# A change to a kernel

A Trainium2 kernel in raw Bass. Each change is traced through the code before it is run; then its result is given, and at the end why.

## The inputs

From the reference program:

~~~python
kernel_name = 'mk_adaln_d1_jaxref_r8_6dfbe1'
~~~

The reference program's inputs, by name, type and shape:

~~~text
L0_attn_x: float32 [4, 512, 128]
L0_attn_Wqkv: float32 [384, 128]
L0_attn_bqkv: float32 [384]
L0_attn_gq: float32 [128]
L0_attn_gk: float32 [128]
L0_attn_Wout: float32 [128, 128]
L0_attn_bout: float32 [128]
L0_attn_gout: float32 [128]
L0_ffn_w_router: float32 [8, 128]
L0_ffn_w_gate: float32 [8, 256, 128]
L0_ffn_w_up: float32 [8, 256, 128]
L0_ffn_w_down: float32 [8, 128, 256]
L0_ffn_ln_gamma: float32 [128]
L0_ffn_ln_beta: float32 [128]
L0_c: float32 [4, 128]
L0_wmod: float32 [128, 768]
~~~

## The kernel

This version passes the check below. Parts that the changes do not touch are left out, as marked.

~~~python
import concourse.bass as bass
from concourse import mybir
from contextlib import ExitStack
P = 128
B, L, D = 4, 512, 128
NT = L // P
TOKENS = B * L
TT = TOKENS // P
H, DH = 16, 8
NE, FF, TOPK = 8, 256, 2
FB = FF // P
RMS_EPS = 1.1920929e-07
LIN_EPS = 1e-06
LN_EPS = 1e-05
THETA = 10000.0
REGION = TOKENS + P
DEAD_ROW = NE * REGION
TILES = TOPK * TT + NE - 1
STAGES = 4
RING = 12
Y_RING = 8
GROUP = 4
TAB = -(-TILES // GROUP) * GROUP
REC = D + 2
W_ALL = 2 * FF + FB * D
W_RING = 3
W_POOL = 5
SKIP = 1 << 20
LOW = 32
SEL = LOW + B
C_ID = 0
C_BLK = C_ID + P
C_HEAD = C_BLK + D
C_UP = C_HEAD + H
C_EXP = C_UP + P
C_BASE = C_EXP + NE
C_COS = C_BASE + NE
C_SIN = C_COS + NT * DH
C_ALL = C_SIN + NT * DH
R_SEL = 0
R_TILE = R_SEL + B * P
R_ALL = R_TILE + TAB * NE
V_BQKV, V_BOUT, V_GQ, V_GK, V_GOUT, V_GAMMA, V_BETA, V_ALL = 0, 384, 512, 640, 768, 896, 1024, 1152
W_QKV, W_OUT, W_ROUTER, W_ATT = 0, 3 * D, 4 * D, 4 * D + NE
def adaln_block(nc, x, watt, wexp, wmod, cond, vecs, consts, rows, dests, out):
# ... lines 46 to 50 left out
    ALU = mybir.AluOpType
    ACT = mybir.ActivationFunctionType
    AX = mybir.AxisListType
    sorted_rows = nc.dram_tensor("sorted_rows", [DEAD_ROW + P, REC], F32).ap()
    expert_rows = nc.dram_tensor("expert_rows", [TOPK * TOKENS, D], F32).ap()
# ... lines 56 to 59 left out
    with ctx:
        def sb(name, shape, dt=F32):
            return ctx.enter_context(nc.sbuf_tensor(name, shape, dt))
        def sem(name):
            return ctx.enter_context(nc.semaphore(name))
        x_sb = sb("x_sb", [P, TT, D])
        cst = sb("cst", [P, C_ALL])
        row_sb = sb("row_sb", [SEL, R_ALL])
# ... lines 68 to 70 left out
        bias_in = sb("bias_in", [LOW + 1, 4 * D])
        bias_parts = sb("bias_parts", [LOW + 1, 4 * D], F32R)
        ones_r = sb("ones_r", [LOW + 1, P], F32R)
        watt_sb = sb("watt_sb", [P, W_ATT])
        wq_hi = sb("wq_hi", [P, 3 * D], F32R)
        wq_lo = sb("wq_lo", [P, 3 * D], F32R)
        wmod_sb = sb("wmod_sb", [P, 6 * D])
        cond_sb = sb("cond_sb", [P, B])
        scond = sb("scond", [P, SEL])
        ones16 = sb("ones16", [P, P], BF16)
        up16 = sb("up16", [P, P], BF16)
        neg_half = sb("neg_half", [P, NT])
        half_pair = sb("half_pair", [P, NT, 2])
        rope_c = sb("rope_c", [P, NT, 2 * D])
        rope_s = sb("rope_s", [P, NT, 2 * D])
        mcol = sb("mcol", [P, 2, 2, B])
        mod4 = sb("mod4", [SEL, 4, D])
# ... lines 88 to 91 left out
        sel_r = sb("sel_r", [SEL, B, P], F32R)
# ... lines 93 to 157 left out
        before = sb("before", [1, TAB])
# ... lines 159 to 161 left out
        w_in = sb("w_in", [P, W_RING, W_ALL])
        w_high = sb("w_high", [P, NE, W_ALL], F32R)
# ... lines 164 to 180 left out
        ta_ps, tb_ps, v_ps, n_ps, m_ps, w_ps = [ctx.enter_context(nc.psum_tensor(f"bank{i}", [P, 512], F32)) for i in range(6)]
        qk_ps = ctx.enter_context(nc.psum_tensor("qk_ps", [P, NT, 2, D], F32))
        VK, DEN = 0, 160
        LG, RK, CNT = 0, 64, 128
        xT_bank, g_bank, hT_bank, y_bank = (ta_ps, tb_ps), (v_ps, n_ps), (m_ps, w_ps), (qk_ps[:, 0:2], qk_ps[:, 2:4])
        s = {n: sem(n) for n in (
            "ld_x0 ld_x1 ld_x2 ld_x3 ld_cst ld_gqk ld_vec ld_bias ld_cond ld_mod ld_att ld_rows ld_dest "
            "bias_zero bias_hi bias_ok onesr_ok wq_hi_ok wq_ok scond0 scond_ok sel_r_ok ones_ok up_ok exp_ok rope_ok vone_ok "
            "modcol_ps mcol_ok mod4_ps mod4_ok row_step row_parts_ok modbc_ps modbc_ok beta_ps beta_ok "
            "moments1 ve1_ok rs1_ok nm1_ok z_ok zT_ps hf_ok hT_hi_ok hT_ok qkv_ps v_ok qk_ok ssq_ok msq_ok rqk_ok "
            "ra_ok rot_ok kf_ok qT_ps qfT_ok vk_ps kv_ok res_ps den_ok rden_ok attn_ok aT_ps attnT_ok o_ps o_ok "
            "oss_ok oms_ok ors_ok og_ok x2_ok moments2 ve2_ok rs2_ok nm2_ok z2_ok h2T_ps h2T_ok h2c_ok h2_ok dup_ok "
            "lg_ps choose_step gap_ok tanh_ok sel_ok selsum_ok carry_ok carry16_ok rank_ps "
            "pos_ok posk_ok slot_ok pad_ok pad_dest_ok scat0 scat1 "
            "cnt_ps cnt_ok nt_ok table_step tab_ok pads_out w_hi w_lo w_hi2 w_lo2 "
            "xT_ps xT_hi xT_ok gu_ps gact_ok hid_ok hidT_ps hidT_hi hidT_ok y_ps yrow_ok "
            "xb_ok ysum_ok moments3 ve3_ok rs3_ok nm3_ok z3_ok fin_ok res_ok").split()}
        ld_w = [sem(f"ld_w{q}") for q in range(W_RING)]
        ld_tile = [sem(f"ld_tile{q}") for q in range(RING)]
        y_out = [sem(f"y_out{q}") for q in range(Y_RING)]
        ld_y = [sem(f"ld_y{b}") for b in range(B)]
        stored = sem("stored")
        block = ctx.enter_context(nc.Block())
        ident = cst[:, C_ID:C_ID + P]
        def pipeline(count, stages):
            for n in range(count + max(k for k, _ in stages)):
                for k, stage in stages:
                    if 0 <= n - k < count:
                        stage(n - k)
        def followed(stage, then, item=0):
            def both(b):
                stage(b)
                if b == item:
                    then()
            return both
        def table_values(engine, entries, max_val):
            _, values = nc.values_load_multi_w_load_instructions(
                entries, engines=[engine], min_val=0, max_val=max_val,
                skip_runtime_bounds_check_because="the entries are within this range by the arithmetic that makes them")
            return values
        @block.sync
        def _(sp):
            sp.dma_start(x_sb[:, 0:NT, :], x_v[:, 0:NT, :]).then_inc(s["ld_x0"], 16)
            sp.dma_start(cst[:], consts).then_inc(s["ld_cst"], 16)
            sp.dma_start(gqk[:], vecs[:, V_GQ:V_GQ + 2 * D].to_broadcast([P, 2 * D])).then_inc(s["ld_gqk"], 16)
            sp.dma_start(watt_sb[:], watt).then_inc(s["ld_att"], 16)
            for b in range(1, B):
                sp.dma_start(x_sb[:, b * NT:(b + 1) * NT, :], x_v[:, b * NT:(b + 1) * NT, :]).then_inc(s[f"ld_x{b}"], 16)
            sp.dma_start(dest_sb[:], dests).then_inc(s["ld_dest"], 16)
            for e in range(NE):
                if e >= W_RING:
                    sp.wait_ge(s["w_lo"], e - W_RING + 1)
                sp.dma_start(w_in[:, e % W_RING], wexp[:, e]).then_inc(ld_w[e % W_RING], 16)
            sp.wait_ge(s["pad_dest_ok"], 1)
            sp.dma_start(sorted_rows[DEAD_ROW:DEAD_ROW + P, :], pad[:]).then_inc(s["pads_out"], 16)
            sp.wait_ge(s["cnt_ok"], 1)
            for e in range(NE):
                if e % GROUP == 0:
                    counts = table_values(mybir.EngineType.SP, cnt_i[0:1, e:e + GROUP], TOKENS)
                sp.dma_start(sorted_rows[bass.ds(counts[e % GROUP] + e * REGION, P), :], pad[:]).then_inc(s["pads_out"], 16)
            sp.wait_ge(s["tab_ok"], 1)
            sp.wait_ge(s["pads_out"], 16 * (NE + 1))
            sp.wait_ge(s["scat0"], 16 * NT * TOPK * 2)
            sp.wait_ge(s["scat1"], 16 * NT * TOPK * 2)
            for j in range(TILES):
                q = j % RING
                if j % GROUP == 0:
                    first_rows = table_values(mybir.EngineType.SP, tile_tab[0:1, 1, j:j + GROUP], DEAD_ROW)
                if j >= RING:
                    last = j - RING
                    sp.wait_ge(s["xT_ps"], last + 1)
                    sp.wait_ge(s["hid_ok"], last + 1)
                    sp.wait_ge(y_out[last % Y_RING], 16 * (last // Y_RING + 1))
                sp.dma_start(xt[:, q, :], sorted_rows[bass.ds(first_rows[j % GROUP], P), :]).then_inc(ld_tile[q], 16)
            for q in range(Y_RING):
                sp.wait_ge(y_out[q], 16 * len(range(q, TILES, Y_RING)))
            for b in range(B):
                for k in range(TOPK):
                    sp.dma_start(yk[b][:, k], rows_v[:, k, b * NT:(b + 1) * NT, :]).then_inc(ld_y[b], 16)
            for b in range(B):
                sp.wait_ge(s["res_ok"], b + 1)
                sp.dma_start(out_v[:, b * NT:(b + 1) * NT, :], res[b]).then_inc(stored, 16)
            sp.wait_ge(stored, 16 * B)
        @block.scalar
        def _(act):
            act.dma_start(cond_sb[:], cond).then_inc(s["ld_cond"], 16)
            act.dma_start(wmod_sb[:], wmod).then_inc(s["ld_mod"], 16)
            act.wait_ge(s["bias_zero"], 1)
            for first in (0, LOW):
                act.dma_start(bias_in[first:first + 1, :], vecs[:, V_BQKV:V_BQKV + 4 * D]).then_inc(s["ld_bias"], 16)
            act.dma_start(vec_sb[:], vecs[:, V_GOUT:V_ALL].to_broadcast([SEL, 3 * D])).then_inc(s["ld_vec"], 16)
            act.dma_start(row_sb[:], rows).then_inc(s["ld_rows"], 16)
            act.wait_ge(s["ld_cond"], 16)
            act.wait_ge(s["scond0"], 1)
            nc.scalar.activation(scond[:, 0:B], cond_sb[:], ACT.Silu)
            nc.scalar.activation(scond[:, LOW:LOW + B], cond_sb[:], ACT.Silu).then_inc(s["scond_ok"], 1)
            act.wait_ge(s["ld_att"], 16)
            nc.scalar.copy(wq_hi[:], watt_sb[:, W_QKV:W_QKV + 3 * D]).then_inc(s["wq_hi_ok"], 1)
            act.wait_ge(s["mod4_ps"], 1)
            nc.scalar.copy(mod4[:].rearrange("b r d -> b (r d)"), n_ps[0:SEL, :]).then_inc(s["mod4_ok"], 1)
            def norm(b):
                act.wait_ge(s["nm1_ok"], b + 1)
                if b >= 2:
                    act.wait_ge(s["zT_ps"], b - 1)
                for i in range(NT):
                    last = nc.scalar.activation(z[:, b % 2, i], x_sb[:, b * NT + i, :], ACT.Identity,
                                                bias=nm1[:, b, i:i + 1], scale=rs1[:, b, i:i + 1])
                last.then_inc(s["z_ok"], 1)
            def modulate(b):
                act.wait_ge(s["zT_ps"], b + 1)
                act.wait_ge(s["mcol_ok"], 2)
                if b >= 1:
                    act.wait_ge(s["hT_ok"], b)
# ... lines 294 to 296 left out
                if b >= 2:
                    act.wait_ge(s["qkv_ps"], 2 * (b - 1))
                nc.scalar.copy(hT_hi[:, b % 2], h_f[:]).then_inc(s["hT_hi_ok"], 1)
            def qk_back(half):
                def stage(b):
                    act.wait_ge(s["qkv_ps"], 2 * b + half + 1)
                    if b >= 2:
                        act.wait_ge(s["ra_ok"], 2 * (b - 2) + half + 1)
                        act.wait_ge(s["ssq_ok"], 2 * (b - 2) + half + 1)
                    t = slice(2 * half, 2 * half + 2)
                    nc.scalar.copy(qk_sb[:, b % 2, t], qk_ps[:, t]).then_inc(s["qk_ok"], 1)
                return stage
            def squares(half):
                def stage(b):
                    act.wait_ge(s["qk_ok"], 2 * b + half + 1)
                    if b >= 1:
                        act.wait_ge(s["ssq_ok"], 2 * b)
                    for i in (2 * half, 2 * half + 1):
                        for j in range(2):
                            last = nc.scalar.activation(sq_junk[:, 2 * i + j], qk_sb[:, b % 2, i, j, :], ACT.Square,
                                                        accum_out=ssq[:, b, i, j:j + 1])
                    last.then_inc(s["ssq_ok"], 1)
                return stage
            def v_back(b):
                act.wait_ge(s["qkv_ps"], 2 * b + 2)
                act.wait_ge(s["vone_ok"], 1)
                if b >= 2:
                    act.wait_ge(s["vk_ps"], b - 1)
                nc.scalar.copy(v_sb[:, b % 2, :, 0:D], v_ps[:].rearrange("p (t d) -> p t d", d=D)).then_inc(s["v_ok"], 1)
            def keys(b):
# ... lines 327 to 332 left out
                last.then_inc(s["kf_ok"], 1)
            def queries(b):
                act.wait_ge(s["qT_ps"], b + 1)
                if b >= 2:
                    act.wait_ge(s["res_ps"], b - 1)
                nc.scalar.activation(qfT[:, b % 2], ta_ps[:], ACT.Relu).then_inc(s["qfT_ok"], 1)
            def attn_back(b):
                act.wait_ge(s["aT_ps"], b + 1)
                if b >= 2:
                    act.wait_ge(s["o_ps"], b - 1)
                nc.scalar.copy(attnT[:, b % 2], tb_ps[:]).then_inc(s["attnT_ok"], 1)
            def out_back(b):
                act.wait_ge(s["o_ps"], b + 1)
                if b >= 2:
                    act.wait_ge(s["og_ok"], b - 1)
                nc.scalar.copy(o_sb[:, b % 2].rearrange("p t d -> p (t d)"), n_ps[:]).then_inc(s["o_ok"], 1)
            def out_squares(b):
                act.wait_ge(s["o_ok"], b + 1)
                if b >= 1:
                    act.wait_ge(s["oss_ok"], b)
                for i in range(NT):
                    last = nc.scalar.activation(o_junk[:, i], o_sb[:, b % 2, i], ACT.Square, accum_out=oss[:, b, i:i + 1])
                last.then_inc(s["oss_ok"], 1)
            def norm2(b):
                act.wait_ge(s["nm2_ok"], b + 1)
                if b >= 2:
# ... lines 359 to 363 left out
                last.then_inc(s["z2_ok"], 1)
            def modulate2(b):
                act.wait_ge(s["h2T_ps"], b + 1)
                if b >= 2:
                    act.wait_ge(s["lg_ps"], b - 1)
                nc.scalar.activation(h2T[:, b % 2], tb_ps[:], ACT.Identity, bias=mcol[:, 1, 0, b:b + 1],
                                     scale=mcol[:, 1, 1, b:b + 1]).then_inc(s["h2T_ok"], 1)
            def repeat_row(b):
                act.wait_ge(s["h2_ok"], b + 1)
                nc.scalar.copy(rec[:, b % 2, :, 1, 0:D], rec[:, b % 2, :, 0, 0:D]).then_inc(s["dup_ok"], 1)
            def router_tanh(b):
                act.wait_ge(s["gap_ok"], 2 * b + 2)
                nc.scalar.activation(tanh_gap[:], gap[:], ACT.Tanh, scale=0.5).then_inc(s["tanh_ok"], 1)
            def modulation_rows():
                for b, ps in enumerate((w_ps, n_ps, tb_ps, m_ps)):
                    act.wait_ge(s["modbc_ps"], b + 1)
                    nc.scalar.copy(mod_bc[:, b], ps[:].rearrange("p (r d) -> p r d", d=D)).then_inc(s["modbc_ok"], 1)
            pipeline(B, [(4, attn_back), (2, norm), (3, v_back), (5, repeat_row), (3, keys), (4, out_back), (4, out_squares),
                         (3, queries), (5, router_tanh), (2, followed(modulate, modulation_rows)), (2, qk_back(0)),
                         (2, squares(0)), (4, norm2), (2, qk_back(1)), (4, modulate2), (2, squares(1))])
            for e in range(W_POOL, NE):
                act.wait_ge(ld_w[e % W_RING], 16 * (e // W_RING + 1))
                nc.scalar.copy(w_high[:, e], w_in[:, e % W_RING]).then_inc(s["w_hi2"], 1)
            act.wait_ge(s["beta_ps"], 1)
            nc.scalar.copy(beta_bc[:].rearrange("p b d -> p (b d)"), tb_ps[:]).then_inc(s["beta_ok"], 1)
            def x_high(j):
                act.wait_ge(s["xT_ps"], j + 1)
                if j >= 2:
                    act.wait_ge(s["gu_ps"], j - 1)
                nc.scalar.copy(xT[:, j % 2, 0, :], xT_bank[j % 2][:, 0:P]).then_inc(s["xT_hi"], 1)
            def gate(j):
                act.wait_ge(s["gu_ps"], j + 1)
                if j >= 2:
                    act.wait_ge(s["hid_ok"], j - 1)
                nc.scalar.activation(gact[:, j % 2, :], g_bank[j % 2][:, 0:FF], ACT.Silu).then_inc(s["gact_ok"], 1)
            def hid_high(j):
                act.wait_ge(s["hidT_ps"], j + 1)
                if j >= 2:
                    act.wait_ge(s["y_ps"], j - 1)
                nc.scalar.copy(hidT[:, j % 2, 0, :], hT_bank[j % 2][:, 0:FF]).then_inc(s["hidT_hi"], 1)
            def y_back(j):
                act.wait_ge(s["y_ps"], j + 1)
                if j >= Y_RING:
                    act.wait_ge(y_out[j % Y_RING], 16 * (j // Y_RING))
                nc.scalar.copy(yrow[:, j % Y_RING, :], y_bank[j % 2][:, 0, 0]).then_inc(s["yrow_ok"], 1)
            pipeline(TILES, [(STAGES, y_back), (0, x_high), (1, gate), (2, hid_high)])
            for b in range(B):
# ... lines 411 to 419 left out
        def _(pool):
            g = nc.gpsimd
            g.memset(bias_in[:], 0.0).then_inc(s["bias_zero"], 1)
            g.memset(scond[:], 0.0).then_inc(s["scond0"], 1)
            g.memset(neg_half[:], -0.5).then_inc(s["exp_ok"], 1)
            g.memset(half_pair[:, :, 0:1], 0.5).then_inc(s["exp_ok"], 1)
            g.memset(half_pair[:, :, 1:2], -0.5).then_inc(s["exp_ok"], 1)
            g.memset(v_sb[:, :, :, D:D + 1], 1.0).then_inc(s["vone_ok"], 1)
            g.memset(pad[:], 0.0).then_inc(s["pad_ok"], 1)
            pool.wait_ge(s["pad_ok"], 1)
            g.memset(pad[:, D + 1:D + 2].bitcast(I32), SKIP).then_inc(s["pad_dest_ok"], 1)
            pool.wait_ge(s["exp_ok"], 3)
            def scale_and_shift(b, ve, rs, nm, ve_ok, rs_ok, nm_ok):
                pool.wait_ge(ve_ok, b + 1)
                g.tensor_tensor(rs[:, b], ve[:, b], neg_half[:], ALU.pow).then_inc(rs_ok, 1)
                pool.wait_ge(rs_ok, b + 1)
                g.tensor_tensor(nm[:, b], nm[:, b], rs[:, b], ALU.mult).then_inc(nm_ok, 1)
            def norm_scale(b):
                scale_and_shift(b, ve1, rs1, nm1, s["ve1_ok"], s["rs1_ok"], s["nm1_ok"])
            def norm2_scale(b):
                scale_and_shift(b, ve2, rs2, nm2, s["ve2_ok"], s["rs2_ok"], s["nm2_ok"])
            def qk_scale(b):
                pool.wait_ge(s["ssq_ok"], 2 * b + 2)
                g.tensor_scalar(msq[:, b], ssq[:, b], 1.0 / D, RMS_EPS, ALU.mult, ALU.add).then_inc(s["msq_ok"], 1)
                pool.wait_ge(s["msq_ok"], b + 1)
                g.tensor_tensor(rqk[:, b], msq[:, b], half_pair[:], ALU.pow).then_inc(s["rqk_ok"], 1)
            def out_scale(b):
                pool.wait_ge(s["oss_ok"], b + 1)
                g.tensor_scalar(oms[:, b], oss[:, b], 1.0 / D, RMS_EPS, ALU.mult, ALU.add).then_inc(s["oms_ok"], 1)
                pool.wait_ge(s["oms_ok"], b + 1)
                g.tensor_tensor(ors[:, b], oms[:, b], neg_half[:], ALU.pow).then_inc(s["ors_ok"], 1)
            def scatter(i, k):
                def stage(b):
                    pool.wait_ge(s["slot_ok"], b + 1)
                    pool.wait_ge(s["dup_ok"], b + 1)
                    g.indirect_dma_start(
                        out=sorted_rows, out_offset=bass.IndirectOffsetOnAxis(ap=slot[:, b % 2, i, k:k + 1], axis=0),
                        in_=rec[:, b % 2, i, k, :], in_offset=None).then_inc(s[f"scat{b % 2}"], 16)
                return stage
            pool.wait_ge(s["ld_gqk"], 16)
            pool.wait_ge(s["ld_cst"], 16)
            heads = lambda ap: ap.rearrange("p (m e) -> p m e", e=DH)
            gains = heads(gqk[:])
            pairs = lambda ap: ap.rearrange("p m (c two) -> p m c two", two=2)
            for i in range(NT):
                cos = cst[:, C_COS + i * DH:C_COS + (i + 1) * DH].unsqueeze(1).to_broadcast([P, 2 * H, DH])
                g.tensor_tensor(heads(rope_c[:, i]), gains, cos, ALU.mult).then_inc(s["rope_ok"], 1)
            norm_scale(0)
            for i in range(NT):
                sin = pairs(cst[:, C_SIN + i * DH:C_SIN + (i + 1) * DH].unsqueeze(1).to_broadcast([P, 2 * H, DH]))
                for c in range(2):
                    g.tensor_tensor(pairs(heads(rope_s[:, i]))[:, :, :, c], pairs(gains)[:, :, :, 1 - c], sin[:, :, :, c],
                                    ALU.mult).then_inc(s["rope_ok"], 1)
            def split_weights(e):
                pool.wait_ge(ld_w[e % W_RING], 16 * (e // W_RING + 1))
                g.tensor_copy(w_high[:, e], w_in[:, e % W_RING]).then_inc(s["w_hi"], 1)
                pool.wait_ge(s["w_hi"], e + 1)
                g.tensor_tensor(w_low[:, e], w_in[:, e % W_RING], w_high[:, e].bitcast(F32), ALU.subtract).then_inc(s["w_lo"], 1)
            def norm_scale_later(b):
                if b > 0:
                    norm_scale(b)
            def scatters(tiles):
                return [(5 if n >= 2 else 4, scatter(n // TOPK, n % TOPK)) for n in tiles]
            def split(first, count):
                return lambda: [split_weights(e) for e in range(first, first + count)]
            pipeline(B, scatters(range(2, 7)) + [(2, followed(qk_scale, split(2, 2)))] + scatters([7])
                     + [(3, followed(out_scale, split(4, 1))), (0, followed(norm_scale_later, split(0, 2), 1))]
                     + scatters([0, 1]) + [(3, norm2_scale)])
            for j in range(TILES):
                q = j % RING
                pool.wait_ge(s["yrow_ok"], j + 1)
                g.indirect_dma_start(
                    out=expert_rows, out_offset=bass.IndirectOffsetOnAxis(ap=xt[:, q, D + 1:D + 2].bitcast(U32), axis=0),
# ... lines 493 to 497 left out
        def _(dve):
# ... lines 499 to 510 left out
            def all_stats(b):
                dve.wait_ge(s[f"ld_x{b}"], 16)
                layer_stats(b, lambda i: x_sb[:, b * NT + i, :], st1, mv1, nm1, ve1, s["moments1"], s["ve1_ok"])
            def first_stats():
                all_stats(0)
            def stats(b):
                if b > 0:
                    all_stats(b)
            def stats2(b):
                dve.wait_ge(s["x2_ok"], b + 1)
                layer_stats(b, lambda i: x_sb[:, b * NT + i, :], st2, mv2, nm2, ve2, s["moments2"], s["ve2_ok"])
            def low_part(b):
                dve.wait_ge(s["hT_hi_ok"], b + 1)
                if b >= 2:
                    dve.wait_ge(s["qkv_ps"], 2 * (b - 1))
                v.tensor_tensor(hT_lo[:, b % 2], h_f[:], hT_hi[:, b % 2].bitcast(F32), ALU.subtract).then_inc(s["hT_ok"], 1)
            def rotate(half):
                def stage(b):
                    t = slice(2 * half, 2 * half + 2)
                    n = 2 * b + half + 1
                    flat = lambda ap: ap.rearrange("p t q d -> p (t q d)")
                    pairs = lambda ap: ap.rearrange("p (m two) -> p m two", two=2)
                    r_a, r_b, qk = flat(ra[:, b % 2, t]), flat(rb[:, t]), flat(qk_sb[:, b % 2, t])
                    rc, rs = (rope[:, t].rearrange("p t d -> p (t d)") for rope in (rope_c, rope_s))
                    dve.wait_ge(s["qk_ok"], n)
                    dve.wait_ge(s["rope_ok"], 3 * NT)
                    if b >= 2:
                        dve.wait_ge(s["kf_ok"], b - 1)
                        dve.wait_ge(s["qT_ps"], b - 1)
                    v.tensor_tensor(r_a, qk, rc, ALU.mult)
                    v.tensor_tensor(pairs(r_b)[:, :, 0], pairs(qk)[:, :, 1], pairs(rs)[:, :, 0], ALU.mult)
                    v.tensor_tensor(pairs(r_b)[:, :, 1], pairs(qk)[:, :, 0], pairs(rs)[:, :, 1], ALU.mult).then_inc(s["ra_ok"], 1)
                    dve.wait_ge(s["ra_ok"], n)
                    v.tensor_tensor(r_a, r_a, r_b, ALU.add).then_inc(s["rot_ok"], 1)
                return stage
            def summary(b):
                dve.wait_ge(s["vk_ps"], b + 1)
                if b >= 2:
                    dve.wait_ge(s["res_ps"], b - 1)
                v.tensor_tensor(kv[:, b % 2, 0:D], m_ps[:, VK:VK + D], cst[:, C_BLK:C_BLK + D], ALU.mult)
                v.tensor_scalar(kv[:, b % 2, D:D + H], cst[:, C_HEAD:C_HEAD + H], m_ps[:, VK + D:VK + D + 1], None,
                                ALU.mult).then_inc(s["kv_ok"], 1)
# ... lines 553 to 567 left out
            def gate_out(b):
                dve.wait_ge(s["o_ok"], b + 1)
                dve.wait_ge(s["modbc_ok"], B)
                v.tensor_tensor(og[:], o_sb[:, b % 2],
                                mod_bc[:, b, 0:1].to_broadcast([P, NT, D]), ALU.mult).then_inc(s["og_ok"], 1)
# ... lines 573 to 588 left out
            def choose(b):
# ... lines 590 to 601 left out
                v.tensor_tensor(gap[:, :, 0], top[:, :, 0], top[:, :, 1], ALU.subtract).then_inc(s["gap_ok"], 1)
                v.tensor_tensor(gap[:, :, 1], top[:, :, 1], top[:, :, 0], ALU.subtract).then_inc(s["gap_ok"], 1)
                dve.wait_ge(s["choose_step"], 5 * b + 3)
                v.tensor_copy(topf[:], topi[:, :, 0:TOPK]).then_inc(s["choose_step"], 1)
# ... lines 606 to 614 left out
                v.tensor_tensor(sel16[:], onehot[:, :, 0], onehot[:, :, 1], ALU.add).then_inc(s["sel_ok"], 1)
            def place(b):
                dve.wait_ge(s["rank_ps"], b + 1)
                v.tensor_tensor(pos[:], w_ps[:, RK:RK + NT * NE].rearrange("p (t e) -> p t e", e=NE),
# ... lines 619 to 639 left out
            dve.wait_ge(s["ones_ok"], 1)
            v.tensor_copy(ones_r[:], ones16[0:LOW + 1]).then_inc(s["onesr_ok"], 1)
            v.memset(carry[:], 0.0).then_inc(s["carry_ok"], 1)
            v.memset(carry16[:], 0.0).then_inc(s["carry16_ok"], 1)
            v.memset(nt_one[:], 1.0).then_inc(s["ones_ok"], 1)
            first_stats()
            dve.wait_ge(s["modcol_ps"], 1)
            cols = m_ps[:, 0:4 * B].rearrange("p (n c b) -> p n c b", n=2, c=2)
            v.tensor_copy(mcol[:, :, 0], cols[:, :, 0]).then_inc(s["mcol_ok"], 1)
            v.tensor_scalar_add(mcol[:, :, 1], cols[:, :, 1], 1.0).then_inc(s["mcol_ok"], 1)
            dve.wait_ge(s["wq_hi_ok"], 1)
            v.tensor_tensor(wq_lo[:], watt_sb[:, W_QKV:W_QKV + 3 * D], wq_hi[:].bitcast(F32), ALU.subtract).then_inc(s["wq_ok"], 1)
            dve.wait_ge(s["ld_bias"], 32)
            v.tensor_copy(bias_parts[:], bias_in[:]).then_inc(s["bias_hi"], 1)
            dve.wait_ge(s["bias_hi"], 1)
            v.tensor_tensor(bias_parts[LOW:LOW + 1], bias_in[LOW:LOW + 1], bias_parts[LOW:LOW + 1].bitcast(F32),
                            ALU.subtract).then_inc(s["bias_ok"], 1)
            dve.wait_ge(s["ld_rows"], 16)
            v.tensor_copy(sel_r[:].rearrange("r b p -> r (b p)"), row_sb[:, R_SEL:R_SEL + B * P]).then_inc(s["sel_r_ok"], 1)
            def modulation_rows():
                dve.wait_ge(s["mod4_ok"], 1)
                gates = mod4[:, 0:4:3]
                v.tensor_scalar(mod_sgn[:], gates, 0.0, 0.5, ALU.is_ge, ALU.subtract).then_inc(s["row_step"], 1)
                v.scalar_tensor_tensor(out=mod_mag[:], in0=gates, scalar=-1.0, in1=gates, op0=ALU.mult,
                                       op1=ALU.max).then_inc(s["row_step"], 1)
                v.tensor_scalar_add(mod_row[:, 1], mod4[:, 2], 1.0)
                v.tensor_copy(mod_row[:, 2], mod4[:, 1])
                dve.wait_ge(s["row_step"], 2)
                v.tensor_scalar(mod_mag[:], mod_mag[:], 0.25, 2.0, ALU.max, ALU.mult).then_inc(s["row_step"], 1)
                dve.wait_ge(s["row_step"], 3)
                v.tensor_tensor(mod_mag[:], mod_sgn[:], mod_mag[:], ALU.mult).then_inc(s["row_step"], 1)
                dve.wait_ge(s["row_step"], 4)
                dve.wait_ge(s["ld_vec"], 16)
                v.tensor_tensor(mod_row[:, 0], mod_mag[:, 0], vec_sb[:, 0:D], ALU.mult)
                v.tensor_tensor(mod_row[:, 3:5], mod_mag[:, 1:2].to_broadcast([SEL, 2, D]),
                                vec_sb[:, D:3 * D].rearrange("b (r d) -> b r d", d=D), ALU.mult).then_inc(s["row_step"], 1)
                dve.wait_ge(s["row_step"], 5)
                v.tensor_copy(row_parts[:], mod_row[:]).then_inc(s["row_step"], 1)
                dve.wait_ge(s["row_step"], 6)
                v.tensor_tensor(row_parts[LOW:SEL], mod_row[LOW:SEL], row_parts[LOW:SEL].bitcast(F32),
                                ALU.subtract).then_inc(s["row_parts_ok"], 1)
                v.tensor_copy(up16[:], cst[:, C_UP:C_UP + P]).then_inc(s["up_ok"], 1)
            modulation_rows()
            pipeline(B, [(5, place), (3, summary), (4, residual), (2, low_part), (4, stats2), (0, stats), (3, divide),
                         (2, rotate(0)), (2, rotate(1)), (4, record_rows), (4, choose), (3, gate_out)])
            dve.wait_ge(s["cnt_ps"], 1)
            v.tensor_copy(cnt_i[:], w_ps[0:1, CNT:CNT + NE]).then_inc(s["cnt_ok"], 1)
            v.tensor_scalar_add(cnt_p[:], w_ps[0:1, CNT:CNT + NE], float(P - 1)).then_inc(s["nt_ok"], 1)
            dve.wait_ge(s["nt_ok"], 1)
            v.tensor_single_scalar(nt_i[:], cnt_p[:], 7, ALU.arith_shift_right).then_inc(s["nt_ok"], 1)
            dve.wait_ge(s["nt_ok"], 2)
            v.tensor_copy(nt_f[:], nt_i[:]).then_inc(s["nt_ok"], 1)
            dve.wait_ge(s["nt_ok"], 3)
            v.tensor_tensor_scan(nt_cum[:], nt_one[:], nt_f[:], 0.0, ALU.mult, ALU.add).then_inc(s["nt_ok"], 1)
            dve.wait_ge(s["nt_ok"], 4)
            tiles = row_sb[0:1, R_TILE:R_TILE + TAB * NE].rearrange("p (j e) -> p j e", e=NE)
            v.tensor_tensor(past[:], tiles, nt_cum[:].unsqueeze(1).to_broadcast([1, TAB, NE]), ALU.is_ge).then_inc(s["table_step"], 1)
            dve.wait_ge(s["table_step"], 1)
            v.tensor_tensor(pastn[:], past[:], nt_f[:].unsqueeze(1).to_broadcast([1, TAB, NE]), ALU.mult).then_inc(s["table_step"], 1)
            v.tensor_reduce(ex_f[:], past[:], AX.X, ALU.add).then_inc(s["table_step"], 1)
            dve.wait_ge(s["table_step"], 2)
            v.tensor_reduce(before[:], pastn[:], AX.X, ALU.add).then_inc(s["table_step"], 1)
            dve.wait_ge(s["table_step"], 3)
            v.tensor_scalar(tile_tab[:, 0], ex_f[:], float(NE - 1), None, ALU.min)
            v.tensor_scalar(row_f[:], ex_f[:], float(REGION), None, ALU.mult).then_inc(s["table_step"], 1)
            dve.wait_ge(s["table_step"], 4)
            v.tensor_tensor(ahead[:], tiles[:, :, 0], before[:], ALU.subtract).then_inc(s["table_step"], 1)
            dve.wait_ge(s["table_step"], 6)
            dve.wait_ge(s["table_step"], 5)
            v.scalar_tensor_tensor(out=row_f[:], in0=ahead[:], scalar=float(P), in1=row_f[:], op0=ALU.mult,
                                   op1=ALU.add).then_inc(s["table_step"], 1)
            dve.wait_ge(s["table_step"], 7)
            v.tensor_scalar(tile_tab[:, 1], row_f[:], float(DEAD_ROW), None, ALU.min).then_inc(s["tab_ok"], 1)
            for n, e in enumerate(range(W_POOL, NE)):
                dve.wait_ge(s["w_hi2"], n + 1)
                v.tensor_tensor(w_low[:, e], w_in[:, e % W_RING], w_high[:, e].bitcast(F32), ALU.subtract).then_inc(s["w_lo2"], 1)
            dve.wait_ge(s["beta_ok"], 1)
            for b in range(B):
                rows_b = x_sb[:, b * NT:(b + 1) * NT, :]
                last = v.tensor_tensor(rows_b, rows_b, beta_bc[:, b:b + 1].to_broadcast([P, NT, D]), ALU.add)
            last.then_inc(s["xb_ok"], 1)
            def x_low(j):
                dve.wait_ge(s["xT_hi"], j + 1)
                v.tensor_tensor(xT[:, j % 2, 1, :], xT_bank[j % 2][:, 0:P], xT[:, j % 2, 0, :].bitcast(F32),
                                ALU.subtract).then_inc(s["xT_ok"], 1)
            def hidden(j):
                dve.wait_ge(s["gact_ok"], j + 1)
                if j >= 2:
                    dve.wait_ge(s["hidT_ps"], j - 1)
                v.scalar_tensor_tensor(out=hid[:, j % 2, :], in0=gact[:, j % 2, :], scalar=xt[:, j % RING, D:D + 1],
                                       in1=g_bank[j % 2][:, FF:2 * FF], op0=ALU.mult, op1=ALU.mult).then_inc(s["hid_ok"], 1)
            def hid_low(j):
                dve.wait_ge(s["hidT_hi"], j + 1)
                v.tensor_tensor(hidT[:, j % 2, 1, :], hT_bank[j % 2][:, 0:FF], hidT[:, j % 2, 0, :].bitcast(F32),
                                ALU.subtract).then_inc(s["hidT_ok"], 1)
            pipeline(TILES, [(0, x_low), (1, hidden), (2, hid_low)])
            def sum_stats(b):
                dve.wait_ge(ld_y[b], 32)
                if b >= 2:
                    dve.wait_ge(s["z3_ok"], b - 1)
                v.tensor_tensor(ysum[:, b % 2], yk[b][:, 0], yk[b][:, 1], ALU.add).then_inc(s["ysum_ok"], 1)
                dve.wait_ge(s["ysum_ok"], b + 1)
                layer_stats(b, lambda i: ysum[:, b % 2, i], st3, mv3, nm3, ve3, s["moments3"], s["ve3_ok"])
# ... lines 743 to 751 left out
        def _(pe):
# ... lines 753 to 758 left out
            last.then_inc(s["modcol_ps"], 1)
            mm(n_ps[0:SEL, :], scond[:], wmod_sb[:, 2 * D:6 * D], start=True, stop=True).then_inc(s["mod4_ps"], 1)
            def turn_z(b):
                pe.wait_ge(s["ld_cst"], 16)
                pe.wait_ge(s["z_ok"], b + 1)
# ... lines 764 to 766 left out
                    last = turn(ta_ps[:, i * P:(i + 1) * P], z[:, b % 2, i], ident)
                last.then_inc(s["zT_ps"], 1)
            def modulation_rows():
                pe.wait_ge(s["row_parts_ok"], 1)
                pe.wait_ge(s["sel_r_ok"], 1)
                rows4 = row_parts[:, 0:4].rearrange("b r d -> b (r d)")
                pe.wait_ge(s["mcol_ok"], 2)
                pe.wait_ge(s["mod4_ok"], 1)
                for b, ps in enumerate((w_ps, n_ps, tb_ps, m_ps)):
                    mm(ps[:], sel_r[:, b], rows4, start=True, stop=True).then_inc(s["modbc_ps"], 1)
            def project(half):
                def stage(b):
                    pe.wait_ge(s["hT_ok"], b + 1)
                    pe.wait_ge(s["wq_ok"], 1)
                    pe.wait_ge(s["bias_ok"], 1)
                    pe.wait_ge(s["onesr_ok"], 1)
                    if b >= 1:
                        pe.wait_ge(s["qk_ok"], 2 * (b - 1) + half + 1)
                        pe.wait_ge(s["v_ok"], b)
                    for i in (2 * half, 2 * half + 1):
                        hi, lo = (part[:, b % 2, i * P:(i + 1) * P] for part in (hT_hi, hT_lo))
                        for dst, c in ((qk_ps[:, i].rearrange("p q d -> p (q d)"), slice(0, 2 * D)),
                                       (v_ps[:, i * D:(i + 1) * D], slice(2 * D, 3 * D))):
                            mm(dst, ones_r[:], bias_parts[:, c], start=True, stop=False)
                            mm(dst, hi, wq_hi[:, c], start=False, stop=False)
                            mm(dst, hi, wq_lo[:, c], start=False, stop=False)
                            last = mm(dst, lo, wq_hi[:, c], start=False, stop=True)
                    last.then_inc(s["qkv_ps"], 1)
                return stage
            def turn_q(b):
                pe.wait_ge(s["rot_ok"], 2 * b + 2)
                pe.wait_ge(s["hf_ok"], b + 1)
                for i in range(NT):
                    last = turn(ta_ps[:, i * P:(i + 1) * P], ra[:, b % 2, i, 0], ident)
                last.then_inc(s["qT_ps"], 1)
            def keys_values(b):
                pe.wait_ge(s["kf_ok"], b + 1)
                pe.wait_ge(s["v_ok"], b + 1)
                if b == 0:
                    pe.wait_ge(s["modbc_ok"], B)
                else:
                    pe.wait_ge(s["den_ok"], b)
                for i in range(NT):
                    last = mm(m_ps[:, VK:VK + D + 1], kf[:, b % 2, i], v_sb[:, b % 2, i], start=(i == 0), stop=(i == NT - 1))
                last.then_inc(s["vk_ps"], 1)
            def attend(b):
                pe.wait_ge(s["kv_ok"], b + 1)
                pe.wait_ge(s["qfT_ok"], b + 1)
                if b >= 1:
                    pe.wait_ge(s["o_ok"], b)
                for i in range(NT):
                    qi = qfT[:, b % 2, i * P:(i + 1) * P]
                    mm(n_ps[:, i * D:(i + 1) * D], qi, kv[:, b % 2, 0:D], start=True, stop=True)
                    last = mm(m_ps[:, DEN + i * H:DEN + (i + 1) * H], qi, kv[:, b % 2, D:D + H], start=True, stop=True)
                last.then_inc(s["res_ps"], 1)
            def turn_attn(b):
                pe.wait_ge(s["attn_ok"], b + 1)
                if b == 0:
                    pe.wait_ge(s["modbc_ok"], 3)
                else:
                    pe.wait_ge(s["h2T_ok"], b)
# ... lines 828 to 830 left out
            def project_out(b):
                pe.wait_ge(s["attnT_ok"], b + 1)
                for i in range(NT):
                    oi = n_ps[:, i * D:(i + 1) * D]
                    mm(oi, ones_r[:], bias_parts[:, 3 * D:4 * D], start=True, stop=False)
                    last = mm(oi, attnT[:, b % 2, i * P:(i + 1) * P], watt_sb[:, W_OUT:W_OUT + D], start=False, stop=True)
                last.then_inc(s["o_ps"], 1)
            def turn_z2(b):
                pe.wait_ge(s["z2_ok"], b + 1)
                pe.wait_ge(s["attnT_ok"], b + 1)
                for i in range(NT):
                    last = turn(tb_ps[:, i * P:(i + 1) * P], z2[:, b % 2, i], ident)
                last.then_inc(s["h2T_ps"], 1)
            def route(b):
                pe.wait_ge(s["h2T_ok"], b + 1)
                if b >= 1:
                    pe.wait_ge(s["pos_ok"], b)
                for i in range(NT):
                    last = mm(w_ps[:, LG + i * NE:LG + (i + 1) * NE], h2T[:, b % 2, i * P:(i + 1) * P],
                              watt_sb[:, W_ROUTER:W_ROUTER + NE], start=True, stop=True)
                last.then_inc(s["lg_ps"], 1)
            def rank(b):
# ... lines 853 to 855 left out
                pe.wait_ge(s["carry16_ok"], b + 1)
                rk = w_ps[:, RK:RK + NT * NE].rearrange("p (t e) -> p t e", e=NE)
                mm(rk, up16[:], sel16[:], start=True, stop=False)
                for d in range(1, NT):
                    mm(rk[:, d:], ones16[:], sel16[:, 0:NT - d], start=False, stop=False)
                mm(rk, ones16[:], carry16[:].unsqueeze(1).to_broadcast([P, NT, NE]), start=False, stop=True).then_inc(s["rank_ps"], 1)
            pipeline(B, [(2, followed(turn_z, modulation_rows)), (3, attend), (2, project(0)), (2, project(1)), (4, turn_z2),
                         (3, turn_attn), (4, route), (3, project_out), (2, turn_q), (4, rank), (2, keys_values)])
            pe.wait_ge(s["h2T_ok"], B)
            pe.wait_ge(s["attnT_ok"], B)
            for b in range(B):
                last = mm(tb_ps[:, b * P:(b + 1) * P], sel_r[:, b], row_parts[:, 4], start=True, stop=True)
            last.then_inc(s["beta_ps"], 1)
            pe.wait_ge(s["carry16_ok"], B + 1)
            mm(w_ps[:, CNT:CNT + NE], ones16[:], carry16[:], start=True, stop=True).then_inc(s["cnt_ps"], 1)
            pe.wait_ge(s["tab_ok"], 1)
            pe.wait_ge(s["beta_ok"], 1)
            pe.wait_ge(s["w_lo"], W_POOL)
            pe.wait_ge(s["w_lo2"], NE - W_POOL)
            def x_turn(j):
                pe.wait_ge(ld_tile[j % RING], 16 * (j // RING) + 16)
                if j >= 2:
                    pe.wait_ge(s["xT_ok"], j - 1)
                turn(xT_bank[j % 2][:, 0:P], xt[:, j % RING, 0:D], ident).then_inc(s["xT_ps"], 1)
# ... lines 880 to 935 left out
def kernel(**inputs):
# ... lines 937 to 957 left out
    aps = {k: nc.dram_tensor(k, v.shape, mybir.dt.from_np(v.dtype), kind="ExternalInput").ap() for k, v in arrays.items()}
    out = nc.dram_tensor("out", (TOKENS, D), mybir.dt.float32, kind="ExternalOutput").ap()
# ... lines 960 to 963 left out
~~~

## The check

Each version is built for the chip and then run in the instruction-level simulator with its race detector on. The run must end, and the outputs must be finite and agree with the reference within bounds. A version can fail by a data race, a semaphore race, a deadlock, NaN or inf, wrong values, a read of memory that it has not written, or a refusal by the build. The simulator fills memory that was never written with NaN and refuses most reads of bytes that still belong to an earlier tile.

## Change 1, to the kernel above

~~~diff
--- before.py
+++ after.py
@@ -76,6 +76,7 @@
         wq_lo = sb("wq_lo", [P, 3 * D], F32R)
         wmod_sb = sb("wmod_sb", [P, 6 * D])
         cond_sb = sb("cond_sb", [P, B])
+        warm = sb("warm", [1, 1])
         scond = sb("scond", [P, SEL])
         ones16 = sb("ones16", [P, P], BF16)
         up16 = sb("up16", [P, P], BF16)
@@ -192,7 +193,7 @@
             "oss_ok oms_ok ors_ok og_ok x2_ok moments2 ve2_ok rs2_ok nm2_ok z2_ok h2T_ps h2T_ok h2c_ok h2_ok dup_ok "
             "lg_ps choose_step gap_ok tanh_ok sel_ok selsum_ok carry_ok carry16_ok rank_ps "
             "pos_ok posk_ok slot_ok pad_ok pad_dest_ok scat0 scat1 "
-            "cnt_ps cnt_ok nt_ok table_step tab_ok pads_out w_hi w_lo w_hi2 w_lo2 "
+            "cnt_ps cnt_ok nt_ok table_step tab_ok pads_out w_hi w_lo w_lo2 "
             "xT_ps xT_hi xT_ok gu_ps gact_ok hid_ok hidT_ps hidT_hi hidT_ok y_ps yrow_ok "
             "xb_ok ysum_ok moments3 ve3_ok rs3_ok nm3_ok z3_ok fin_ok res_ok").split()}
         ld_w = [sem(f"ld_w{q}") for q in range(W_RING)]
@@ -265,19 +266,21 @@
         def _(act):
             act.dma_start(cond_sb[:], cond).then_inc(s["ld_cond"], 16)
             act.dma_start(wmod_sb[:], wmod).then_inc(s["ld_mod"], 16)
+            act.wait_ge(s["scond0"], 1)
+            act.wait_ge(s["exp_ok"], 1)
+            nc.scalar.activation(warm[:], neg_half[0:1, 0:1], ACT.Silu)
             act.wait_ge(s["bias_zero"], 1)
             for first in (0, LOW):
                 act.dma_start(bias_in[first:first + 1, :], vecs[:, V_BQKV:V_BQKV + 4 * D]).then_inc(s["ld_bias"], 16)
             act.dma_start(vec_sb[:], vecs[:, V_GOUT:V_ALL].to_broadcast([SEL, 3 * D])).then_inc(s["ld_vec"], 16)
             act.dma_start(row_sb[:], rows).then_inc(s["ld_rows"], 16)
             act.wait_ge(s["ld_cond"], 16)
-            act.wait_ge(s["scond0"], 1)
             nc.scalar.activation(scond[:, 0:B], cond_sb[:], ACT.Silu)
             nc.scalar.activation(scond[:, LOW:LOW + B], cond_sb[:], ACT.Silu).then_inc(s["scond_ok"], 1)
             act.wait_ge(s["ld_att"], 16)
             nc.scalar.copy(wq_hi[:], watt_sb[:, W_QKV:W_QKV + 3 * D]).then_inc(s["wq_hi_ok"], 1)
-            act.wait_ge(s["mod4_ps"], 1)
-            nc.scalar.copy(mod4[:].rearrange("b r d -> b (r d)"), n_ps[0:SEL, :]).then_inc(s["mod4_ok"], 1)
+            act.wait_ge(s["ld_bias"], 32)
+            nc.scalar.copy(bias_parts[:], bias_in[:]).then_inc(s["bias_hi"], 1)
             def norm(b):
                 act.wait_ge(s["nm1_ok"], b + 1)
                 if b >= 2:
@@ -374,16 +377,26 @@
             def router_tanh(b):
                 act.wait_ge(s["gap_ok"], 2 * b + 2)
                 nc.scalar.activation(tanh_gap[:], gap[:], ACT.Tanh, scale=0.5).then_inc(s["tanh_ok"], 1)
+            def modulation_copy():
+                act.wait_ge(s["mod4_ps"], 1)
+                nc.scalar.copy(mod4[:].rearrange("b r d -> b (r d)"), n_ps[0:SEL, :]).then_inc(s["mod4_ok"], 1)
             def modulation_rows():
-                for b, ps in enumerate((w_ps, n_ps, tb_ps, m_ps)):
+                for b, ps in enumerate((w_ps, n_ps, tb_ps, w_ps)):
                     act.wait_ge(s["modbc_ps"], b + 1)
                     nc.scalar.copy(mod_bc[:, b], ps[:].rearrange("p (r d) -> p r d", d=D)).then_inc(s["modbc_ok"], 1)
+            def high_parts(first, end):
+                for e in range(first, end):
+                    act.wait_ge(ld_w[e % W_RING], 16 * (e // W_RING + 1))
+                    nc.scalar.copy(w_high[:, e], w_in[:, e % W_RING]).then_inc(s["w_hi"], 1)
+            between = {0: modulation_rows, 1: lambda: high_parts(0, 3), 2: lambda: high_parts(3, W_POOL)}
+            def rest_of_squares(b):
+                squares(1)(b)
+                if b in between:
+                    between[b]()
             pipeline(B, [(4, attn_back), (2, norm), (3, v_back), (5, repeat_row), (3, keys), (4, out_back), (4, out_squares),
-                         (3, queries), (5, router_tanh), (2, followed(modulate, modulation_rows)), (2, qk_back(0)),
-                         (2, squares(0)), (4, norm2), (2, qk_back(1)), (4, modulate2), (2, squares(1))])
-            for e in range(W_POOL, NE):
-                act.wait_ge(ld_w[e % W_RING], 16 * (e // W_RING + 1))
-                nc.scalar.copy(w_high[:, e], w_in[:, e % W_RING]).then_inc(s["w_hi2"], 1)
+                         (3, queries), (5, router_tanh), (2, followed(modulate, modulation_copy)), (2, qk_back(0)),
+                         (2, squares(0)), (4, norm2), (2, qk_back(1)), (4, modulate2), (2, rest_of_squares)])
+            high_parts(W_POOL, NE)
             act.wait_ge(s["beta_ps"], 1)
             nc.scalar.copy(beta_bc[:].rearrange("p b d -> p (b d)"), tb_ps[:]).then_inc(s["beta_ok"], 1)
             def x_high(j):
@@ -456,6 +469,7 @@
                         out=sorted_rows, out_offset=bass.IndirectOffsetOnAxis(ap=slot[:, b % 2, i, k:k + 1], axis=0),
                         in_=rec[:, b % 2, i, k, :], in_offset=None).then_inc(s[f"scat{b % 2}"], 16)
                 return stage
+            norm_scale(0)
             pool.wait_ge(s["ld_gqk"], 16)
             pool.wait_ge(s["ld_cst"], 16)
             heads = lambda ap: ap.rearrange("p (m e) -> p m e", e=DH)
@@ -464,15 +478,12 @@
             for i in range(NT):
                 cos = cst[:, C_COS + i * DH:C_COS + (i + 1) * DH].unsqueeze(1).to_broadcast([P, 2 * H, DH])
                 g.tensor_tensor(heads(rope_c[:, i]), gains, cos, ALU.mult).then_inc(s["rope_ok"], 1)
-            norm_scale(0)
             for i in range(NT):
                 sin = pairs(cst[:, C_SIN + i * DH:C_SIN + (i + 1) * DH].unsqueeze(1).to_broadcast([P, 2 * H, DH]))
                 for c in range(2):
                     g.tensor_tensor(pairs(heads(rope_s[:, i]))[:, :, :, c], pairs(gains)[:, :, :, 1 - c], sin[:, :, :, c],
                                     ALU.mult).then_inc(s["rope_ok"], 1)
             def split_weights(e):
-                pool.wait_ge(ld_w[e % W_RING], 16 * (e // W_RING + 1))
-                g.tensor_copy(w_high[:, e], w_in[:, e % W_RING]).then_inc(s["w_hi"], 1)
                 pool.wait_ge(s["w_hi"], e + 1)
                 g.tensor_tensor(w_low[:, e], w_in[:, e % W_RING], w_high[:, e].bitcast(F32), ALU.subtract).then_inc(s["w_lo"], 1)
             def norm_scale_later(b):
@@ -482,8 +493,8 @@
                 return [(5 if n >= 2 else 4, scatter(n // TOPK, n % TOPK)) for n in tiles]
             def split(first, count):
                 return lambda: [split_weights(e) for e in range(first, first + count)]
-            pipeline(B, scatters(range(2, 7)) + [(2, followed(qk_scale, split(2, 2)))] + scatters([7])
-                     + [(3, followed(out_scale, split(4, 1))), (0, followed(norm_scale_later, split(0, 2), 1))]
+            pipeline(B, scatters(range(2, 7)) + [(2, followed(qk_scale, split(0, 2), 1))] + scatters([7])
+                     + [(3, followed(followed(out_scale, split(2, 1), 1), split(3, 2), 2)), (0, norm_scale_later)]
                      + scatters([0, 1]) + [(3, norm2_scale)])
             for j in range(TILES):
                 q = j % RING
@@ -643,20 +654,18 @@
             v.memset(carry16[:], 0.0).then_inc(s["carry16_ok"], 1)
             v.memset(nt_one[:], 1.0).then_inc(s["ones_ok"], 1)
             first_stats()
+            dve.wait_ge(s["wq_hi_ok"], 1)
+            v.tensor_tensor(wq_lo[:], watt_sb[:, W_QKV:W_QKV + 3 * D], wq_hi[:].bitcast(F32), ALU.subtract).then_inc(s["wq_ok"], 1)
+            dve.wait_ge(s["bias_hi"], 1)
+            v.tensor_tensor(bias_parts[LOW:LOW + 1], bias_in[LOW:LOW + 1], bias_parts[LOW:LOW + 1].bitcast(F32),
+                            ALU.subtract).then_inc(s["bias_ok"], 1)
             dve.wait_ge(s["modcol_ps"], 1)
             cols = m_ps[:, 0:4 * B].rearrange("p (n c b) -> p n c b", n=2, c=2)
             v.tensor_copy(mcol[:, :, 0], cols[:, :, 0]).then_inc(s["mcol_ok"], 1)
             v.tensor_scalar_add(mcol[:, :, 1], cols[:, :, 1], 1.0).then_inc(s["mcol_ok"], 1)
-            dve.wait_ge(s["wq_hi_ok"], 1)
-            v.tensor_tensor(wq_lo[:], watt_sb[:, W_QKV:W_QKV + 3 * D], wq_hi[:].bitcast(F32), ALU.subtract).then_inc(s["wq_ok"], 1)
-            dve.wait_ge(s["ld_bias"], 32)
-            v.tensor_copy(bias_parts[:], bias_in[:]).then_inc(s["bias_hi"], 1)
-            dve.wait_ge(s["bias_hi"], 1)
-            v.tensor_tensor(bias_parts[LOW:LOW + 1], bias_in[LOW:LOW + 1], bias_parts[LOW:LOW + 1].bitcast(F32),
-                            ALU.subtract).then_inc(s["bias_ok"], 1)
-            dve.wait_ge(s["ld_rows"], 16)
-            v.tensor_copy(sel_r[:].rearrange("r b p -> r (b p)"), row_sb[:, R_SEL:R_SEL + B * P]).then_inc(s["sel_r_ok"], 1)
             def modulation_rows():
+                dve.wait_ge(s["ld_rows"], 16)
+                v.tensor_copy(sel_r[:].rearrange("r b p -> r (b p)"), row_sb[:, R_SEL:R_SEL + B * P]).then_inc(s["sel_r_ok"], 1)
                 dve.wait_ge(s["mod4_ok"], 1)
                 gates = mod4[:, 0:4:3]
                 v.tensor_scalar(mod_sgn[:], gates, 0.0, 0.5, ALU.is_ge, ALU.subtract).then_inc(s["row_step"], 1)
@@ -679,8 +688,7 @@
                 v.tensor_tensor(row_parts[LOW:SEL], mod_row[LOW:SEL], row_parts[LOW:SEL].bitcast(F32),
                                 ALU.subtract).then_inc(s["row_parts_ok"], 1)
                 v.tensor_copy(up16[:], cst[:, C_UP:C_UP + P]).then_inc(s["up_ok"], 1)
-            modulation_rows()
-            pipeline(B, [(5, place), (3, summary), (4, residual), (2, low_part), (4, stats2), (0, stats), (3, divide),
+            pipeline(B, [(5, place), (3, summary), (4, residual), (2, followed(low_part, modulation_rows)), (4, stats2), (0, stats), (3, divide),
                          (2, rotate(0)), (2, rotate(1)), (4, record_rows), (4, choose), (3, gate_out)])
             dve.wait_ge(s["cnt_ps"], 1)
             v.tensor_copy(cnt_i[:], w_ps[0:1, CNT:CNT + NE]).then_inc(s["cnt_ok"], 1)
@@ -710,8 +718,8 @@
                                    op1=ALU.add).then_inc(s["table_step"], 1)
             dve.wait_ge(s["table_step"], 7)
             v.tensor_scalar(tile_tab[:, 1], row_f[:], float(DEAD_ROW), None, ALU.min).then_inc(s["tab_ok"], 1)
-            for n, e in enumerate(range(W_POOL, NE)):
-                dve.wait_ge(s["w_hi2"], n + 1)
+            for e in range(W_POOL, NE):
+                dve.wait_ge(s["w_hi"], e + 1)
                 v.tensor_tensor(w_low[:, e], w_in[:, e % W_RING], w_high[:, e].bitcast(F32), ALU.subtract).then_inc(s["w_lo2"], 1)
             dve.wait_ge(s["beta_ok"], 1)
             for b in range(B):
@@ -770,9 +778,9 @@
                 pe.wait_ge(s["row_parts_ok"], 1)
                 pe.wait_ge(s["sel_r_ok"], 1)
                 rows4 = row_parts[:, 0:4].rearrange("b r d -> b (r d)")
-                pe.wait_ge(s["mcol_ok"], 2)
-                pe.wait_ge(s["mod4_ok"], 1)
-                for b, ps in enumerate((w_ps, n_ps, tb_ps, m_ps)):
+                for b, ps in enumerate((w_ps, n_ps, tb_ps, w_ps)):
+                    if ps is w_ps and b > 0:
+                        pe.wait_ge(s["modbc_ok"], 1)
                     mm(ps[:], sel_r[:, b], rows4, start=True, stop=True).then_inc(s["modbc_ps"], 1)
             def project(half):
                 def stage(b):
@@ -802,9 +810,8 @@
             def keys_values(b):
                 pe.wait_ge(s["kf_ok"], b + 1)
                 pe.wait_ge(s["v_ok"], b + 1)
-                if b == 0:
-                    pe.wait_ge(s["modbc_ok"], B)
-                else:
+                pe.wait_ge(s["mcol_ok"], 2)
+                if b >= 1:
                     pe.wait_ge(s["den_ok"], b)
                 for i in range(NT):
                     last = mm(m_ps[:, VK:VK + D + 1], kf[:, b % 2, i], v_sb[:, b % 2, i], start=(i == 0), stop=(i == NT - 1))
@@ -812,7 +819,9 @@
             def attend(b):
                 pe.wait_ge(s["kv_ok"], b + 1)
                 pe.wait_ge(s["qfT_ok"], b + 1)
-                if b >= 1:
+                if b == 0:
+                    pe.wait_ge(s["modbc_ok"], 2)
+                else:
                     pe.wait_ge(s["o_ok"], b)
                 for i in range(NT):
                     qi = qfT[:, b % 2, i * P:(i + 1) * P]
@@ -843,7 +852,9 @@
                 last.then_inc(s["h2T_ps"], 1)
             def route(b):
                 pe.wait_ge(s["h2T_ok"], b + 1)
-                if b >= 1:
+                if b == 0:
+                    pe.wait_ge(s["modbc_ok"], B)
+                else:
                     pe.wait_ge(s["pos_ok"], b)
                 for i in range(NT):
                     last = mm(w_ps[:, LG + i * NE:LG + (i + 1) * NE], h2T[:, b % 2, i * P:(i + 1) * P],
@@ -859,7 +870,7 @@
                 for d in range(1, NT):
                     mm(rk[:, d:], ones16[:], sel16[:, 0:NT - d], start=False, stop=False)
                 mm(rk, ones16[:], carry16[:].unsqueeze(1).to_broadcast([P, NT, NE]), start=False, stop=True).then_inc(s["rank_ps"], 1)
-            pipeline(B, [(2, followed(turn_z, modulation_rows)), (3, attend), (2, project(0)), (2, project(1)), (4, turn_z2),
+            pipeline(B, [(2, turn_z), (3, attend), (2, project(0)), (2, followed(project(1), modulation_rows)), (4, turn_z2),
                          (3, turn_attn), (4, route), (3, project_out), (2, turn_q), (4, rank), (2, keys_values)])
             pe.wait_ge(s["h2T_ok"], B)
             pe.wait_ge(s["attnT_ok"], B)
~~~

### Trace

1. The hunks, in the diff's order.
 - `warm` [1,1] is a new SBUF tensor.
 - `w_hi2` is dropped, so `w_hi` serves all eight experts.
 - Act gains waits on `scond0` and `exp_ok`, then a Silu into `warm`. The `scond0` wait moves up. The `mod4` copy leaves the prologue and a `bias_parts` copy enters.
 - Act pipeline: `modulation_copy` follows `modulate(0)`. `modulation_rows` follows the last squares of item 0 and reads w, n, tb, w banks. `high_parts` goes after squares of items 1 and 2, and the remainder after the pipeline.
 - Pool: `norm_scale(0)` precedes the rope work. `split_weights` loses its copy and its `ld_w` wait. Splits are rescheduled.
 - DVE: `wq_lo` and the bias work precede `mcol`. The `bias_parts` copy and `ld_bias` wait go. `sel_r` and `modulation_rows` move behind `low_part(0)`. The tail waits on `w_hi`.
 - PE: `modulation_rows` moves behind `project(1)(0)`, loses two waits, and its fourth target is `w_ps` instead of `m_ps`. `keys_values`, `attend` and `route` get new waits.

2. `warm`. The operand `neg_half[0:1, 0:1]` is written by Pool with the first of three `exp_ok` increments. Could `exp_ok >= 1` be met by a later memset? All three increments come from Pool instructions. The Trainium skill's GPSIMD page says that an instruction completes when all eight cores are done, and that a core starts its share of the next one only after its share of the current one. The `half_pair` memsets therefore cannot complete before the `neg_half` memset. Nothing reads `warm`. Pool waits for nothing before these memsets, so Act cannot block there. Growth is one element.

3. `scond`. The Pool memset is followed by `scond0`. Act waits for that ahead of the warm-up, hence ahead of both writes to `scond`.

4. `bias_parts`. Act waits `bias_zero`, issues two DMAs into rows 0 and 32 (16 each), and waits `ld_bias` 32 before copying all 33 rows. DVE waits `bias_hi` 1, then reads `bias_in[LOW]` and rewrites `bias_parts[LOW]`. Is the removed `ld_bias` wait on DVE missed? The `bias_hi` increment sits on the Act copy, which ran after that wait, so the data is ordered. PE still waits `bias_ok`. An Act copy into F32R is legal as `wq_hi` is produced by the same kind of instruction, with SBUF at both ends.

5. `mod4` and `n_ps`. PE writes `n_ps[0:SEL]` and raises `mod4_ps`. Act copies it after `modulate(0)`. The next PE write to `n_ps` is in `modulation_rows`. Its direct `mod4_ok` wait is gone; does anything cover it? PE waits `row_parts_ok`, raised by DVE after `dve.wait_ge(s["mod4_ok"], 1)`. Ordered.

6. Trip 2, for a cycle.
 - Act: `norm(0)`, `modulate(0)` (needs `zT_ps` 1, `mcol_ok` 2), `modulation_copy`, `qk_back(0)(0)`, and so on to squares, then `modulation_rows`.
 - DVE: it has `mcol` before the pipeline. `low_part(0)` gives `hT_ok` 1, then it waits `ld_rows`, `mod4_ok`, `ld_vec`, and raises `row_parts_ok`. After that come `stats(2)` and the rotations.
 - PE: `turn_z(0)`, both projections on `hT_ok` 1, then `row_parts_ok` and the four matmuls, then `turn_q(0)`.
 - Act reaches `qk_back` only after `mod4_ok`. DVE needs nothing from Act's `modulation_rows`. PE needs `modbc_ok` 1 only for its fourth matmul, and Act raises that on `modbc_ps` 1.
 - `mcol` needs `modcol_ps` from PE's prologue (partly left out); its operands come from Act's `scond` work and `wmod`. DVE's earlier wait on `wq_hi_ok` and `bias_hi` is served by Act before the pipeline.
 No cycle.

7. Banks of the broadcast. `w_ps` is written by matmul 0, read by Act copy 0 (`modbc_ok` 1), and written again only after `pe.wait_ge(s["modbc_ok"], 1)`. Act then waits `modbc_ps` 4. `w_ps` is next written by `route(0)`, behind `modbc_ok` 4; `rank(0)` follows on PE. `n_ps`: `attend(0)` waits `modbc_ok` 2, which counts the copy of `n_ps`. `tb_ps`: `turn_attn(0)` waits 3. Act's copies run in order, so 2 means the first two.

8. `m_ps`. DVE reads modulation columns there and raises `mcol_ok` twice. The next PE write is `keys_values(0)`, now with `pe.wait_ge(s["mcol_ok"], 2)`. For b = 1 it adds `den_ok` 1. `attend(0)` writes `m_ps` only after `kv_ok` 1, which follows `vk_ps`. Does some reader of `mod_bc` rely on the removed `modbc_ok` B in `keys_values`? `gate_out` waits B itself at trip 3. The bodies of `residual` and `record_rows` are left out, but they start at trip 4 on the same engine after that wait.

9. Weight ring. Slots are e % 3. SP loads 0, 1, 2 freely; load e from 3 on needs `w_lo` e − 2.
 - Act trip 3: squares of item 1 give `ssq_ok` 4, then copies 0, 1, 2 make `w_hi` 3.
 - Pool trip 3: `qk_scale(1)` waits `ssq_ok` 4, then splits 0 and 1 give `w_lo` 2. SP loads 3 and 4.
 - Act trip 4 end: copies 3 and 4 wait `ld_w[0]` 32 and `ld_w[1]` 32.
 Could Pool sit before splits 0 and 1 on something from Act's trip 4? Pool's trip 2 needs `ssq_ok` 2 and `nm1` of item 2, from DVE `stats(2)`. Scatters start at trip 4. So it arrives.
 - Split 2 follows `out_scale(1)` at Pool trip 4, needing `oss_ok` 2 from Act trip 5. Splits 3 and 4 follow `out_scale(2)` at trip 5, needing `oss_ok` 3 from Act trip 6.
 - Act copies 5 to 7 run after its pipeline, needing `w_lo` 3, 4, 5, all Pool work that Act has already fed.
 No cycle here.

10. Reuse of a slot by SP. Load 3 overwrites slot 0 after `w_lo` 1. Pool's subtract 0 waited `w_hi` 1, hence also the Act copy and its `ld_w` wait. Load 7 overwrites slot 1 after `w_lo` 5, past expert 4. Pool's removed `ld_w` wait is thus covered through `w_hi`. DVE's tail waits `w_hi` 6, 7, 8 for e = 5, 6, 7; the old form waited 1, 2, 3 on its own counter. Only Act increments `w_hi` now, in order 0 to 7. PE's `w_lo` 5 and `w_lo2` 3 still cover everything.

11. Pool's early `norm_scale(0)`. It waits `ve1_ok` 1 from `first_stats`, and uses `neg_half`, covered by `exp_ok` 3 above it. The rope products follow, and DVE still waits `rope_ok` 12. `first_stats` calls `layer_stats`, left out; its printed argument list names only DVE-side counters.

12. `sel_r` and `up16`. `sel_r` is read by PE after `sel_r_ok`. `up16` now lands at DVE trip 2, long before `rank(0)` at trip 4; the head of `rank` is left out.

13. Later trips. Act `norm(3)` at trip 5 needs `nm1_ok` 4 from Pool trip 3, which first needs `oss_ok` 1 from Act trip 4, and that comes from `out_squares(0)` ahead of trip 4's weight copies. SP is delayed, but its outstanding work (pads, tiles) is waited on only after the pipelines; all `x` loads are issued before the weight loop.

14. Weighing. No fault was met. The riskiest new access is the second write to `w_ps`, closed by `pe.wait_ge(s["modbc_ok"], 1)` and, for its reader, `pe.wait_ge(s["modbc_ok"], B)` in `route`. The remaining doubt is in the left-out bodies. The forecast is that the version passes.

Verdict before the run: it passes the check (chance of passing: 88 in 100).

### Result

The version passed the check.

## Why change 1 passed

A near version failed with a data race:

~~~text
RaceCondition: Single-core race (core 0)
WRITE(scond) without proper synchronization with prior op READ(scond) which is Activation instruction #3, but this WRITE is only synchronized with Activation instructions through #0.
Prior Instruction I-548 : ACT Activation wait:S[scond0]>=1 out=[dt.float32@warm_set:[[1, 1], [1, 1]]] in=[dt.float32@scond_set:[[36, 1], [1, 1]], 0, 1, 0] func=ActivationFunctionType.Silu 
Current Instruction I-555 : ACT Activation wait:S[ld_cond]>=16 out=[dt.float32@scond_set:[[36, 128], [1, 4]]] in=[dt.float32@cond_sb_set:[[4, 128], [1, 4]], 0, 1, 0] func=ActivationFunctionType.Silu 
~~~

From that version to this one:

~~~diff
--- before.py
+++ after.py
@@ -268,5 +268,6 @@
             act.dma_start(wmod_sb[:], wmod).then_inc(s["ld_mod"], 16)
             act.wait_ge(s["scond0"], 1)
-            nc.scalar.activation(warm[:], scond[0:1, 0:1], ACT.Silu)
+            act.wait_ge(s["exp_ok"], 1)
+            nc.scalar.activation(warm[:], neg_half[0:1, 0:1], ACT.Silu)
             act.wait_ge(s["bias_zero"], 1)
             for first in (0, LOW):
@@ -388,8 +389,9 @@
                     act.wait_ge(ld_w[e % W_RING], 16 * (e // W_RING + 1))
                     nc.scalar.copy(w_high[:, e], w_in[:, e % W_RING]).then_inc(s["w_hi"], 1)
-            between = {0: modulation_rows, 1: lambda: high_parts(0, 2), 2: lambda: high_parts(2, 4), 3: lambda: high_parts(4, W_POOL)}
+            between = {0: modulation_rows, 1: lambda: high_parts(0, 3), 2: lambda: high_parts(3, W_POOL)}
             def rest_of_squares(b):
                 squares(1)(b)
-                between[b]()
+                if b in between:
+                    between[b]()
             pipeline(B, [(4, attn_back), (2, norm), (3, v_back), (5, repeat_row), (3, keys), (4, out_back), (4, out_squares),
                          (3, queries), (5, router_tanh), (2, followed(modulate, modulation_copy)), (2, qk_back(0)),
@@ -492,6 +494,6 @@
             def split(first, count):
                 return lambda: [split_weights(e) for e in range(first, first + count)]
-            pipeline(B, scatters(range(2, 7)) + [(2, followed(qk_scale, split(0, 2), 2))] + scatters([7])
-                     + [(3, followed(out_scale, split(2, 3), 1)), (0, norm_scale_later)]
+            pipeline(B, scatters(range(2, 7)) + [(2, followed(qk_scale, split(0, 2), 1))] + scatters([7])
+                     + [(3, followed(followed(out_scale, split(2, 1), 1), split(3, 2), 2)), (0, norm_scale_later)]
                      + scatters([0, 1]) + [(3, norm2_scale)])
             for j in range(TILES):
~~~

The change could most easily have broken at the warm-up Silu. Act later writes `scond`, so a warm-up that reads `scond` creates a read followed by a write of the same bytes on one engine. The printed version reads another buffer: `nc.scalar.activation(warm[:], neg_half[0:1, 0:1], ACT.Silu)`, behind `act.wait_ge(s["exp_ok"], 1)`. The only printed write of `neg_half` is the Pool memset that raises `exp_ok` first, and nothing printed reads `warm`.

The near version read `scond[0:1, 0:1]` instead. Its message names that read, I-548, and the following `activation(scond[:, 0:B], cond_sb[:], ACT.Silu)`, I-555, whose wait is only `ld_cond`. That write was "only synchronized with Activation instructions through #0", while the read is Activation instruction #3. The deciding rule comes from the message: position on the Act queue alone does not order this pair. The Trainium skill calls ScalarE's queue strict FIFO but states nothing about this read-then-write, so harm on a chip is not shown.

The near version also scheduled Act's weight copies and Pool's weight splits differently. Its message does not concern them, and what they would have done is not run.

The other moved accesses hold: the second `w_ps` broadcast waits `modbc_ok` 1, `keys_values` waits `mcol_ok` 2, and `route(0)` waits `modbc_ok` 4.

The trace in hindsight. The forecast was right. Step 2 held the facts that settle the point the near version missed, without asking about a later rewrite of the operand: it identified `neg_half` as the operand, its Pool memset as the writer, and noted that nothing reads `warm`. Step 3 covered only the earlier memset of `scond`; it did not name the danger of an Act read before an Act write, which this version lacks. Recounted, step 9 holds: `w_hi` 3 after Act trip 3, `w_lo` 2 after Pool trip 3, and loads 5, 6, 7 need `w_lo` 3, 4, 5. Steps 8, 11 and 12 leaned on the left-out `residual`, `record_rows`, `layer_stats` and `rank`; the pass settles those doubts for the simulator.

To carry over. When a warm-up instruction is added, check that its input is not rewritten later by the same engine without a wait that covers the read or an explicit drain between, since the race detector here did not accept Act queue position as ordering that read before the write.
